# Expert feed-forward rewritten: tokens held stationary for gate and up, hidden activations transposed on the PE before down, weights indexed in fp16 elements, ACT pipeline re-staged

A Trainium2 kernel in raw Bass, reviewed for correctness before it was run.

## The reference

~~~python
import numpy as np
import jax
import jax.numpy as jnp
def _softmax(x, axis=-1):
    return jax.nn.softmax(x, axis=axis)
def _gelu(x):
    return jax.nn.gelu(x, approximate=True)
def _silu(x):
    return jax.nn.silu(x)
def _sigmoid(x):
    return jax.nn.sigmoid(x)
def _layernorm(x, axis=-1, eps=1e-05):
    m = jnp.mean(x, axis=axis, keepdims=True)
    v = jnp.var(x, axis=axis, keepdims=True)
    return (x - m) / jnp.sqrt(v + eps)
def _scatter_add(tgt, idx, src, axis=0):
    return tgt.at[idx].add(src)
def _segment_sum(src, seg, n):
    return jax.ops.segment_sum(src, seg, n)
kernel_name = 'mk_sandwich_d1_jaxref_r4_ddfb4d'
def setup_inputs(seed: int=0):
    np.random.seed(seed)
    _w = jnp.asarray
    def _L0_attn_setup():
        import jax, jax.numpy as jnp
        import numpy as np
        H = 256
        NH = 16
        HD = H // NH
        EPS = 1e-05
        def _attn_block(x, ln_gamma, ln_beta, W_qkv, b_qkv, W_out, b_out):
            B, S, _ = x.shape
            mu = jnp.mean(x, axis=-1, keepdims=True)
            var = jnp.mean(jnp.square(x - mu), axis=-1, keepdims=True)
            xn = (x - mu) / jnp.sqrt(var + EPS) * ln_gamma + ln_beta
            qkv = jnp.einsum('bsh,oh->bso', xn, W_qkv) + b_qkv
            qkv = qkv.reshape(B, S, 3, NH, HD).transpose(2, 0, 3, 1, 4)
            q, k, v = (qkv[0], qkv[1], qkv[2])
            scores = jnp.einsum('bhqd,bhkd->bhqk', q, k) / jnp.sqrt(jnp.asarray(HD, x.dtype))
            probs = jax.nn.softmax(scores, axis=-1)
            ctx = jnp.einsum('bhqk,bhkd->bhqd', probs, v)
            ctx = ctx.transpose(0, 2, 1, 3).reshape(B, S, H)
            out = jnp.einsum('bsh,oh->bso', ctx, W_out) + b_out
            return x + out
        key = jax.random.key(seed)
        ks = jax.random.split(key, 5)
        b_qkv = float(np.sqrt(6.0 / (H + 3 * H)))
        b_out = float(np.sqrt(6.0 / (H + H)))
        return {'hidden_states': jax.random.normal(ks[0], (2, 512, H), dtype=jnp.float32), 'ln_gamma': jnp.ones((H,), jnp.float32), 'ln_beta': jnp.zeros((H,), jnp.float32), 'W_qkv': jax.random.uniform(ks[1], (3 * H, H), jnp.float32, -b_qkv, b_qkv), 'b_qkv': jnp.zeros((3 * H,), jnp.float32), 'W_out': jax.random.uniform(ks[2], (H, H), jnp.float32, -b_out, b_out), 'b_out': jnp.zeros((H,), jnp.float32)}
    _L0_attn_in = _L0_attn_setup()
    def _L0_ffn_setup():
        import jax, jax.numpy as jnp
        import numpy as np
        TOP_K = 2
        key = jax.random.key(seed)
        k1, k2, k3, k4, k5 = jax.random.split(key, 5)
        B, S, D, F, E = (2, 256, 256, 512, 8)
        return {'x': jax.random.normal(k1, (B, S, D), dtype=jnp.float32), 'router_kernel_DE': jax.random.normal(k2, (D, E), dtype=jnp.float32) * 0.02, 'kernel_gating_EDF': jax.random.normal(k3, (E, D, F), dtype=jnp.float32) * 0.02, 'kernel_up_EDF': jax.random.normal(k4, (E, D, F), dtype=jnp.float32) * 0.02, 'kernel_down_EFD': jax.random.normal(k5, (E, F, D), dtype=jnp.float32) * 0.02}
    _L0_ffn_in = _L0_ffn_setup()
    _d = {'L0_attn_hidden_states': _L0_attn_in['hidden_states'], 'L0_attn_ln_gamma': _L0_attn_in['ln_gamma'], 'L0_attn_ln_beta': _L0_attn_in['ln_beta'], 'L0_attn_W_qkv': _L0_attn_in['W_qkv'], 'L0_attn_b_qkv': _L0_attn_in['b_qkv'], 'L0_attn_W_out': _L0_attn_in['W_out'], 'L0_attn_b_out': _L0_attn_in['b_out'], 'L0_ffn_router_kernel_DE': _L0_ffn_in['router_kernel_DE'], 'L0_ffn_kernel_gating_EDF': _L0_ffn_in['kernel_gating_EDF'], 'L0_ffn_kernel_up_EDF': _L0_ffn_in['kernel_up_EDF'], 'L0_ffn_kernel_down_EFD': _L0_ffn_in['kernel_down_EFD']}
    _x0 = _d['L0_attn_hidden_states']
    _d['L0_attn_hidden_states'] = jax.random.normal(jax.random.fold_in(jax.random.key(seed), 1), (16, 512, 256), dtype=_x0.dtype)
    del _x0
    return _d
def reference(L0_attn_hidden_states, L0_attn_ln_gamma, L0_attn_ln_beta, L0_attn_W_qkv, L0_attn_b_qkv, L0_attn_W_out, L0_attn_b_out, L0_ffn_router_kernel_DE, L0_ffn_kernel_gating_EDF, L0_ffn_kernel_up_EDF, L0_ffn_kernel_down_EFD):
    def _L0_attn_ref(hidden_states, ln_gamma, ln_beta, W_qkv, b_qkv, W_out, b_out):
        import jax, jax.numpy as jnp
        import numpy as np
        H = 256
        NH = 16
        HD = H // NH
        EPS = 1e-05
        def _attn_block(x, ln_gamma, ln_beta, W_qkv, b_qkv, W_out, b_out):
            B, S, _ = x.shape
            mu = jnp.mean(x, axis=-1, keepdims=True)
            var = jnp.mean(jnp.square(x - mu), axis=-1, keepdims=True)
            xn = (x - mu) / jnp.sqrt(var + EPS) * ln_gamma + ln_beta
            qkv = jnp.einsum('bsh,oh->bso', xn, W_qkv) + b_qkv
            qkv = qkv.reshape(B, S, 3, NH, HD).transpose(2, 0, 3, 1, 4)
            q, k, v = (qkv[0], qkv[1], qkv[2])
            scores = jnp.einsum('bhqd,bhkd->bhqk', q, k) / jnp.sqrt(jnp.asarray(HD, x.dtype))
            probs = jax.nn.softmax(scores, axis=-1)
            ctx = jnp.einsum('bhqk,bhkd->bhqd', probs, v)
            ctx = ctx.transpose(0, 2, 1, 3).reshape(B, S, H)
            out = jnp.einsum('bsh,oh->bso', ctx, W_out) + b_out
            return x + out
        return _attn_block(hidden_states, ln_gamma, ln_beta, W_qkv, b_qkv, W_out, b_out)
    def _L0_ffn_ref(x, router_kernel_DE, kernel_gating_EDF, kernel_up_EDF, kernel_down_EFD):
        import jax, jax.numpy as jnp
        import numpy as np
        TOP_K = 2
        E = router_kernel_DE.shape[-1]
        x = x.astype(jnp.float32)
        logits_BSE = jnp.einsum('BSD,DE->BSE', x, router_kernel_DE)
        probs_BSE = jax.nn.softmax(logits_BSE.astype(jnp.float32), axis=-1)
        weights_BSK, indices_BSK = jax.lax.top_k(probs_BSE, TOP_K)
        norm_weights_BSK = jax.nn.softmax(weights_BSK, axis=-1)
        one_hot_BSKE = jax.nn.one_hot(indices_BSK, num_classes=E, dtype=x.dtype)
        full_weights_BSE = jnp.sum(one_hot_BSKE * norm_weights_BSK[..., None], axis=2)
        gating_BSEF = jnp.einsum('BSD,EDF->BSEF', x, kernel_gating_EDF)
        act_BSEF = jax.nn.silu(gating_BSEF)
        up_BSEF = jnp.einsum('BSD,EDF->BSEF', x, kernel_up_EDF)
        fuse_BSEF = act_BSEF * up_BSEF
        down_BSED = jnp.einsum('BSEF,EFD->BSED', fuse_BSEF, kernel_down_EFD)
        out_BSD = jnp.einsum('BSED,BSE->BSD', down_BSED, full_weights_BSE)
        return out_BSD.astype(jnp.float32)
    x = L0_attn_hidden_states
    x = x + _layernorm(_L0_attn_ref(_layernorm(x, axis=-1), L0_attn_ln_gamma, L0_attn_ln_beta, L0_attn_W_qkv, L0_attn_b_qkv, L0_attn_W_out, L0_attn_b_out), axis=-1)
    x = x + _layernorm(_L0_ffn_ref(_layernorm(x, axis=-1), L0_ffn_router_kernel_DE, L0_ffn_kernel_gating_EDF, L0_ffn_kernel_up_EDF, L0_ffn_kernel_down_EFD), axis=-1)
    return x
_drawn_inputs = setup_inputs
def setup_inputs(seed=0):
    import zlib
    import numpy as np
    out = dict(_drawn_inputs(seed))
    spreads = {'L0_attn_ln_gamma': (1.0, 0.2),
     'L0_attn_ln_beta': (0.0, 0.1),
     'L0_attn_b_qkv': (0.0, 0.1),
     'L0_attn_b_out': (0.0, 0.1)}
    factors = {}
    for name, (base, spread) in spreads.items():
        noise = np.random.default_rng([zlib.crc32(name.encode()), seed]).standard_normal(out[name].shape)
        drawn = base * np.exp(spread * noise) if base else spread * noise
        out[name] = jnp.asarray(drawn.astype(out[name].dtype))
    for name, factor in factors.items():
        out[name] = (out[name] * factor).astype(out[name].dtype)
    return out
~~~

## The kernel before

This version passed the check below.

Parts that the change does not touch are left out, as marked.

~~~python
from contextlib import ExitStack
import concourse.bass as bass
from concourse import mybir
F32 = mybir.dt.float32
F32R = mybir.dt.float32r
F16 = mybir.dt.float16
I32 = mybir.dt.int32
U8 = mybir.dt.uint8
ALU = mybir.AluOpType
ACT = mybir.ActivationFunctionType
AX_X = mybir.AxisListType.X
P = 128
NH = 16
HD = 16
EPS = 1e-5
G = 4
HG = NH // G
VW = 32
KR = 96
KM = KR + 2
def split3(pe, out, stat_hi, stat_lo, mov_hi, mov_lo):
    n = len(stat_hi)
# ... lines 23 to 31 left out
def prepare_weights(nc, W, w_qkv, b_qkv, w_out, b_out, gamma, beta, xn2_d, table_d, cleared):
    with ExitStack() as ctx:
        def sb(name, shape, dt=F32):
            return ctx.enter_context(nc.sbuf_tensor(name, shape, dt))
        def sem(name):
            return ctx.enter_context(nc.semaphore(name))
# ... lines 38 to 47 left out
        bank = [ctx.enter_context(nc.psum_tensor(f"prep_bank{i}", [P, 512], F32)) for i in range(2)]
# ... lines 49 to 59 left out
        T = xn2_d.shape[0] - P
# ... lines 61 to 66 left out
        with nc.Block() as block:
# ... lines 68 to 109 left out
            def _(pe):
# ... lines 111 to 120 left out
                for c in range(2):
                    last = nc.tensor.matmul(bank[0][:, 0:256], bv_wide[:, c, :], wo_t[:, c, :], start=(c == 0), stop=(c == 1))
                last.then_inc(bo_ready, 1)
            @block.scalar
            def _(act):
                act.wait_ge(loaded, 96)
                for n, (kind, o, c) in enumerate(jobs):
# ... lines 128 to 132 left out
                    else:
                        nc.scalar.activation(wo_t[:, c, cols], bank[n % 2][:, 0:P], ACT.Copy).then_inc(raw_done, 1)
                        nc.scalar.activation(W["wo_hi"][:, c, cols], bank[n % 2][:, 0:P], ACT.Copy).then_inc(hi_done, 1)
            @block.vector
            def _(dve):
                nc.vector.memset(zeros[:], 0.0).then_inc(zeros_ready, 1)
                dve.wait_ge(filler_step, 8)
                nc.vector.tensor_scalar(filler[:, :, :, 2], filler[:, :, :, 2], 511, None, ALU.bitwise_and).then_inc(filler_step, 1)
                nc.vector.tensor_scalar(dest_base[:], dest_base[:], 4, None, ALU.arith_shift_right).then_inc(filler_step, 1)
                dve.wait_ge(filler_step, 10)
                nc.vector.tensor_copy(dest_first[:], dest_base[:]).then_inc(filler_step, 1)
                dve.wait_ge(filler_step, 11)
                nc.vector.tensor_scalar(dest_first[:], dest_first[:], 512.0, float(KE * T), ALU.mult, ALU.add).then_inc(filler_step, 1)
                dve.wait_ge(filler_step, 12)
                nc.vector.tensor_scalar(filler[:, :, :, 2], filler[:, :, :, 2], dest_first[:], None, ALU.add).then_inc(filler_step, 1)
                dve.wait_ge(loaded, 96)
                nc.vector.tensor_tensor(wbeta[:], wq_in[:], beta_rows[:].unsqueeze(1).to_broadcast([P, 6, 256]), ALU.mult).then_inc(bias_step, 1)
# ... lines 150 to 155 left out
                for n, (kind, o, c) in enumerate(jobs):
                    dve.wait_ge(hi_done, n + 1)
                    cols = slice(o * P, (o + 1) * P)
                    if kind == "q":
                        nc.vector.scalar_tensor_tensor(out=W["wq_lo"][:, c, cols], in0=bank[n % 2][:, 0:P],
                                                       scalar=gamma_col[:, c:c + 1], in1=W["wq_hi"][:, c, cols].bitcast(F32),
                                                       op0=ALU.mult, op1=ALU.subtract).then_inc(lo_done, 1)
                    else:
                        nc.vector.tensor_tensor(W["wo_lo"][:, c, cols], bank[n % 2][:, 0:P],
                                                W["wo_hi"][:, c, cols].bitcast(F32), ALU.subtract).then_inc(lo_done, 1)
                dve.wait_ge(bo_ready, 1)
                nc.vector.tensor_tensor(W["bo"][:], bank[0][:, 0:256], bo_rows[:], ALU.add).then_inc(bo_done, 1)
                dve.wait_ge(bo_done, 1)
USES = [
# ... lines 170 to 184 left out
PER = {"mt": 4, "v": 2, "cx": 4, "zt": 2, "cn": 2, "qk": 4, "xt": 2, "out": 2, "lg": 1}
NB = 3
BANK = {(kind, i): n % NB for n, (_, kind, i, _) in enumerate(USES)}
def attention(nc, W, x, y_d, x2_d, xn2_d, lg_d, qk_d, mt_d, router, w_src, w_max):
    B = x.shape[0]
    with ExitStack() as ctx:
        def sb(name, shape, dt=F32):
            return ctx.enter_context(nc.sbuf_tensor("a_" + name, shape, dt))
        def sem(name):
            return ctx.enter_context(nc.semaphore("a_" + name))
# ... lines 195 to 225 left out
        misc = [ctx.enter_context(nc.psum_tensor(f"misc{i}", [P, 512], F32)) for i in range(NB)]
        sm = [ctx.enter_context(nc.psum_tensor(f"sm{i}", [P, 512], F32)) for i in range(2)]
        stp = [ctx.enter_context(nc.psum_tensor(f"stp{i}", [P, 512], F32)) for i in range(2)]
        cacc = ctx.enter_context(nc.psum_tensor("cacc", [P, 512], F32))
# ... lines 230 to 274 left out
        with nc.Block() as block:
# ... lines 276 to 388 left out
            def _(pe):
# ... lines 390 to 443 left out
                def body(b):
                    for s in range(16):
# ... lines 446 to 461 left out
                        if there(b, lag):
# ... lines 463 to 469 left out
                            for h in range(HG):
                                last = te.matmul(cacc[32 * h:32 * h + 32, :], v_aug[:, jq, HG * gq + h, :],
                                                 probs[:, jq % 2, h, :], start=(jq == 0), stop=(jq == 3),
                                                 skip_group_check=True)
                            last.then_inc(pv_done, 1)
                        for slot, kind, i, lag in USES:
                            if slot == s and there(b, lag):
# ... lines 477 to 480 left out
            def _(act):
                sc = nc.scalar
                def extra(b, kind, i, lag):
# ... lines 484 to 487 left out
                    if kind in PER:
                        wait(act, full[kind], PER[kind] * d + i + 1)
                    if kind == "zt":
                        wait(act, full["v"], 2 * d)
                        sc.activation(z_hi[:, i, :], bank[:], ACT.Copy).then_inc(zt_hi, 1)
                    elif kind == "qk":
                        wait(act, qk_w[i // 2], 64 * d)
                        sc.activation(qk_hi[:, i, :], bank[:], ACT.Identity,
                                      bias=W["b_col"][:, (i % 2) * 2 + i // 2:(i % 2) * 2 + i // 2 + 1]).then_inc(qkh, 1)
                    elif kind == "v":
                        wait(act, pv_done, 16 * d + (0 if i else -2))
                        sc.activation(v_aug[:, 2 * i:2 * i + 2, :, 0:HD],
                                      bank[:].rearrange("p (t h d) -> p t h d", t=2, h=NH), ACT.Copy).then_inc(free["v"], 1)
                    elif kind == "ctx":
                        n = 4 * d + i
                        wait(act, pv_done, 4 * (n + 1))
                        wait(act, full["cx"], n - 1)
                        sc.activation(ctx_t[:, i % 2, :], cacc[:], ACT.Copy).then_inc(ctx_evac, 1)
                    elif kind == "cn":
                        wait(act, full["out"], 2 * d)
                        sc.activation(c_hi[:, i, :], bank[:], ACT.Copy).then_inc(cnh, 1)
                    elif kind == "xt":
                        wait(act, full["lg"], d)
                        sc.activation(x_t[:, i, :], bank[:], ACT.Copy).then_inc(free["xt"], 1)
                    elif kind == "lg":
                        wait(act, lg_out, 16 * d)
                        sc.activation(lgt[:], bank[0:8, :], ACT.Copy).then_inc(free["lg"], 1)
                    elif kind == "xn_hi":
                        wait(act, xn2_done, 4 * (d + 1))
                        wait(act, xn2_out, 16 * d)
                        sc.activation(xn_s[:, :, 0, :], xn2[:], ACT.Copy, scale=XS).then_inc(xn_hi, 1)
                    elif kind == "w_load":
                        load_w(i)
                    elif kind == "z":
                        wait(act, y_done, 4 * (d + 1))
                        wait(act, rstd[1], 6 * (d + 1))
                        wait(act, full["zt"], 2 * d)
                        for t in range(4):
                            sc.activation(z[:, t, :], y[:, t, :], ACT.Copy, scale=r2[:, t:t + 1]).then_inc(z_done, 1)
                def load_w(n):
                    if n < 12:
# ... lines 529 to 539 left out
                def body(b):
                    for s in range(16):
# ... lines 542 to 544 left out
                        for r in range(4):
                            if there(b, 0):
# ... lines 547 to 549 left out
                                wait(act, st_full, 4 * q + r + 1)
                                sc.activation(probs[:, j % 2, r, :], stp[r % 2][:], ACT.Exp, scale=HD ** -0.5).then_inc(exp_done, 1)
                            if r == 0:
                                for kind, i, lag in extras.get(s, []):
# ... lines 554 to 556 left out
            def _(dve):
# ... lines 558 to 565 left out
                def normal(k, dst, src, done):
                    for t in range(4):
                        ve.tensor_scalar(dst[:, t, :], src[:, t, :], st[k][:, t, 0:1], rs[k][:, t:t + 1],
                                         ALU.subtract, ALU.mult).then_inc(done, 1)
                def extra(b, kind, i, lag):
                    if not there(b, lag):
# ... lines 572 to 575 left out
                    if kind == "mt":
                        wait(dve, full["mt"], n + 1)
                        wait(dve, mt_w, 16 * (n - 1))
                        ve.tensor_scalar(mt[:, i % 2, 0, :], bank[0:16, 0:P], -1.0, None, ALU.mult).then_inc(mth, 1)
                        wait(dve, mth, n + 1)
                        ve.scalar_tensor_tensor(out=mt[:, i % 2, 1, :], in0=bank[0:16, 0:P], scalar=-1.0,
                                                in1=mt[:, i % 2, 0, :].bitcast(F32), op0=ALU.mult,
                                                op1=ALU.subtract).then_inc(free["mt"], 1)
                    elif kind == "cx":
                        wait(dve, full["cx"], n + 1)
                        wait(dve, full["cn"], 2 * d)
                        v = bank[:].rearrange("p (t h d) -> p t h d", t=4, h=HG)
                        ve.reciprocal(rsum[:].rearrange("p (t h) -> p t h", t=4), v[:, :, :, HD]).then_inc(recip, 1)
# ... lines 589 to 593 left out
                    elif kind == "zt":
                        wait(dve, zt_hi, 2 * d + i + 1)
                        ve.tensor_tensor(z_lo[:, i, :], bank[:], z_hi[:, i, :].bitcast(F32), ALU.subtract).then_inc(free["zt"], 1)
                    elif kind == "cn":
                        wait(dve, cnh, 2 * d + i + 1)
                        ve.tensor_tensor(c_lo[:, i, :], bank[:], c_hi[:, i, :].bitcast(F32), ALU.subtract).then_inc(free["cn"], 1)
                    elif kind == "qk":
                        wait(dve, qkh, n + 1)
                        col = (i % 2) * 2 + i // 2
                        ve.scalar_tensor_tensor(out=qk_lo[:, i, :], in0=bank[:], scalar=W["b_col"][:, col:col + 1],
                                                in1=qk_hi[:, i, :].bitcast(F32), op0=ALU.add,
                                                op1=ALU.subtract).then_inc(free["qk"], 1)
                    elif kind == "out":
                        wait(dve, full["out"], 2 * d + i + 1)
                        wait(dve, yp_done, d + 1)
                        wait(dve, x2_done, d)
# ... lines 610 to 620 left out
                    elif kind == "xn2":
                        wait(dve, rstd[4], 2 * (d + 1))
                        wait(dve, full["xt"], 2 * d)
                        wait(dve, xn_lo, d)
                        normal(4, xn2, x2, xn2_done)
                    elif kind == "xn_lo":
                        wait(dve, xn_hi, d + 1)
                        ve.scalar_tensor_tensor(out=xn_s[:, :, 1, :], in0=xn2[:], scalar=XS, in1=xn_s[:, :, 0, :],
                                                op0=ALU.mult, op1=ALU.subtract).then_inc(xn_lo, 1)
                    elif kind == "stats1":
                        wait(dve, x_in, 16 * (d + 1))
# ... lines 632 to 646 left out
                def body(b):
                    for s in range(16):
# ... lines 649 to 653 left out
                        for r in range(4):
                            if there(b, int(g >= 2)):
                                if j == 0 and r == 0:
                                    wait(dve, full["mt"], 4 * da + ga - 1)
                                wait(dve, sm_full, 64 * da + 16 * ga + 4 * j + r + 1)
                                ve.reduce_max(mx[:, ga % 2, 4 * j + r:4 * j + r + 1], sm[r % 2][:], AX_X).then_inc(max_done[r % 2], 1)
# ... lines 660 to 663 left out
def shared(nc, ctx):
    def sb(name, shape, dt=F32):
        return ctx.enter_context(nc.sbuf_tensor(name, shape, dt))
    return {
        "wq_hi": sb("wq_hi", [P, 2, 768], F32R), "wq_lo": sb("wq_lo", [P, 2, 768], F32R),
        "wo_hi": sb("wo_hi", [P, 2, 256], F32R), "wo_lo": sb("wo_lo", [P, 2, 256], F32R),
        "b_col": sb("b_col", [P, 6]), "bo": sb("bo", [P, 256]),
        "v_aug": sb("v_aug", [P, 4, NH, VW]),
        "q_st": sb("q_st", [KM, G, HG, 512], F32R), "k_st": sb("k_st", [KM, G, HG, 512], F32R),
    }
E = 8
F = 512
KE = 2
WB = 3 * 1024 * 2
XS = 1024.0
U = 8
UP = 4
def tiles_of(T):
    n = KE * T // P + E - 1
    return -(-n // U) * U
def region(T):
    return -(-(T // P + E) // 16) * 16 * P
def route(nc, R, lg_d, table_d, T, w_loader, cleared):
    NT = T // P
    RT = region(T)
    with ExitStack() as ctx:
        def sb(name, shape, dt=F32):
            return ctx.enter_context(nc.sbuf_tensor("r_" + name, shape, dt))
        def sem(name):
            return ctx.enter_context(nc.semaphore("r_" + name))
# ... lines 694 to 714 left out
        bank = [ctx.enter_context(nc.psum_tensor(f"r_bank{i}", [P, 512], F32)) for i in range(3)]
        lg_in, const, turned = sem("lg_in"), sem("const"), sem("turned")
        step = sem("step")
        exp_in, exp_out = sem("exp_in"), sem("exp_out")
        hot_ready, counted = sem("hot_ready"), sem("counted")
        slots_ready, scattered = sem("slots_ready"), sem("scattered")
        w_in, w_hi, w_lo = sem("w_in"), sem("w_hi"), sem("w_lo")
        pay_clear, wm_turned, wm_diag, wm_wide, scaled = sem("pay_clear"), sem("wm_turned"), sem("wm_diag"), sem("wm_wide"), sem("scaled")
        wm = sb("wm", [P, 3])
        wm_col = sb("wm_col", [3, 1])
        diag = sb("diag", [3, 3])
        sbank = ctx.enter_context(nc.psum_tensor("r_sbank", [P, 512], F32))
        w_src, raw = w_loader
        parts = [(e, k) for e in range(E) for k in range(3)]
        def part_of(which, e, k):
            return R[which][:, e * WB + k * 2048:e * WB + (k + 1) * 2048].bitcast(F16)
        with nc.Block() as block:
            @block.sync
            def _(sp):
                sp.dma_start(lgs[:], lg_d).then_inc(lg_in, 16)
                for n, (e, k) in enumerate(parts):
                    if n >= 3:
                        sp.wait_ge(w_lo, n - 2)
                    if n:
                        sp.wait_ge(w_in, 16 * n)
                    sp.dma_start(raw[:, n % 3, :].rearrange("p (c f) -> p c f", c=2 if k < 2 else 4), w_src[k][e]).then_inc(w_in, 16)
            @block.gpsimd
            def _(pool):
# ... lines 743 to 764 left out
                for t in range(NT):
                    for k in range(KE):
                        pool.indirect_dma_start(table_d, bass.IndirectOffsetOnAxis(ap=slot_i[:, t, k:k + 1], axis=0),
                                                pay[:, t, k, :], None).then_inc(scattered, 16)
                pool.wait_ge(scattered, 16 * NT * KE)
            @block.tensor
            def _(pe):
# ... lines 772 to 777 left out
                for t in range(NT):
                    last = nc.tensor.transpose(bank[0][:, t * E:(t + 1) * E], lgs[:, t * P:(t + 1) * P], R["ident"][0:E, 0:E])
                last.then_inc(turned, 1)
                pe.wait_ge(hot_ready, 1)
                pe.wait_ge(const, 3)
# ... lines 783 to 786 left out
            def _(act):
                def split_hi(n):
                    e, k = parts[n]
                    act.wait_ge(w_in, 16 * (n + 1))
                    nc.scalar.activation(part_of("hi", e, k), raw[:, n % 3, :], ACT.Copy, scale=R["w_scale"][:, k:k + 1]).then_inc(w_hi, 1)
                act.wait_ge(scaled, 1)
                act.wait_ge(exp_in, 1)
# ... lines 794 to 801 left out
            def _(dve):
# ... lines 803 to 812 left out
                def split_lo(n):
                    e, k = parts[n]
                    dve.wait_ge(w_hi, n + 1)
                    ve.scalar_tensor_tensor(out=part_of("lo", e, k), in0=raw[:, n % 3, :], scalar=R["w_scale"][:, k:k + 1],
                                            in1=part_of("hi", e, k), op0=ALU.mult, op1=ALU.subtract).then_inc(w_lo, 1)
                chain(ve.reduce_max(wm[:], R["w_max"][:].rearrange("p (k n) -> p k n", k=3), AX_X))
                ve.tensor_scalar(wm[:], wm[:], 2.0 ** -100, None, ALU.max).then_inc(wm_diag, 1)
                dve.wait_ge(wm_turned, 1)
                chain(ve.reduce_max(wm_col[:], sbank[0:3, 0:P], AX_X))
                ve.tensor_scalar(diag[:], R["ident"][0:3, 0:3], wm_col[:], None, ALU.mult).then_inc(wm_diag, 1)
                dve.wait_ge(wm_wide, 1)
                chain(ve.tensor_copy(wm[:], sbank[:, P:P + 3]))
# ... lines 825 to 832 left out
                chain(ve.tensor_tensor(R["y_scale2"][:], R["y_scale"][:], R["y_scale"][:], ALU.mult))
                ve.tensor_scalar(inv[:], inv[:], 2.0 ** 13, None, ALU.mult).then_inc(scaled, 1)
                dve.wait_ge(const, 10)
                chain(ve.tensor_copy(iota[:], iota_i[:]))
                dve.wait_ge(turned, 1)
                chain(ve.tensor_copy(logits[:].rearrange("p t e -> p (t e)"), bank[0][:, 0:NT * E]))
                chain(ve.reduce_max(col["m"][:], logits[:], AX_X))
                ve.tensor_tensor(work[:], logits[:], wide(col["m"][:]), ALU.subtract).then_inc(exp_in, 1)
                dve.wait_ge(exp_out, 1)
                chain(ve.reduce_sum(col["s"][:], prob[:], AX_X))
# ... lines 843 to 852 left out
                ve.tensor_tensor(both[:], hot[0][:], hot[1][:], ALU.add).then_inc(hot_ready, 1)
                ve.tensor_tensor(col["s"][:], col["p1"][:], col["p0"][:], ALU.subtract).then_inc(exp_in, 1)
                for n in range(4):
                    split_lo(n)
# ... lines 857 to 882 left out
                chain(ve.tensor_copy(ntile[:], cnt_i[:]))
                chain(ve.memset(tb[:, 0:1], 0.0))
                for e in range(1, E):
                    chain(ve.tensor_tensor(tb[:, e:e + 1], tb[:, e - 1:e], ntile[:, e - 1:e], ALU.add))
                chain(ve.tensor_scalar(jump[:], ntile[:], float(-P), float(RT), ALU.mult, ALU.add))
                chain(ve.memset(e_f[:], 0.0))
                it = iota[:, 2 * E:]
                chain(ve.tensor_scalar(off_f[:], it, float(P), None, ALU.mult))
                for e in range(1, E):
                    chain(ve.scalar_tensor_tensor(out=e_f[:], in0=it, scalar=tb[:, e:e + 1], in1=e_f[:], op0=ALU.is_ge, op1=ALU.add))
                    chain(ve.tensor_scalar(tmp_f[:], it, tb[:, e:e + 1], jump[:, e - 1:e], ALU.is_ge, ALU.mult))
                    chain(ve.tensor_tensor(off_f[:], off_f[:], tmp_f[:], ALU.add))
                chain(ve.tensor_scalar(R["tile_e"][:], e_f[:], float(WB), None, ALU.mult))
                chain(ve.tensor_copy(R["tile_off"][:], off_f[:]))
                for n in range(4, len(parts)):
                    split_lo(n)
                dve.wait_ge(w_lo, len(parts))
def experts(nc, R, table_d, xn2_d, pair_d, T):
    NTL = tiles_of(T)
    RT = region(T)
    with ExitStack() as ctx:
        def sb(name, shape, dt=F32):
            return ctx.enter_context(nc.sbuf_tensor("e_" + name, shape, dt))
        def sem(name):
            return ctx.enter_context(nc.semaphore("e_" + name))
        pair = sb("pair", [P, U, 4], I32)
        xg = sb("xg", [P, 4, 512], F16)
        x_t = sb("x_t", [P, 2, 512], F16)
        sg = sb("sg", [P, 2, F])
        h = sb("h", [P, 2, F])
        h_hi, h_lo = sb("h_hi", [P, 2, F], F16), sb("h_lo", [P, 2, F], F16)
        yw = sb("yw", [P, 4, 256])
        ident16 = sb("ident16", [P, P], F16)
        ps_x = [ctx.enter_context(nc.psum_tensor(f"ps_x{i}", [P, 512], F16)) for i in range(2)]
        ps_g = [ctx.enter_context(nc.psum_tensor(f"ps_g{i}", [P, 512], F32)) for i in range(2)]
        ps_u = [ctx.enter_context(nc.psum_tensor(f"ps_u{i}", [P, 512], F32)) for i in range(2)]
        ps_y = [ctx.enter_context(nc.psum_tensor(f"ps_y{i}", [P, 512], F32)) for i in range(2)]
        pair_in = [sem(f"pair_in{k}") for k in range(U)]
        x_in, stored = [sem(f"x_in{k}") for k in range(4)], [sem(f"stored{k}") for k in range(4)]
        xt_full, xt_free = sem("xt_full"), sem("xt_free")
        g_full, u_full, sg_done, h_done = sem("g_full"), sem("u_full"), sem("sg_done"), sem("h_done")
        passed, ident_done = sem("passed"), sem("ident_done")
        hh, hl = sem("hh"), sem("hl")
        y_full, yw_done = sem("y_full"), sem("yw_done")
        def wait(eng, s, value):
            if not (isinstance(value, int) and value <= 0):
                eng.wait_ge(s, value)
        def steps(eng, body):
            for k in range(U):
                body(k, k, 0)
            with eng.Fori(1, NTL // U - 1) as o:
                for k in range(U):
                    body(o * U + k, k, o)
            for k in range(U):
                body(NTL - U + k, k, NTL // U - 1)
        def no(i, past):
            return isinstance(i, int) and not 0 <= past < NTL
        with nc.Block() as block:
            @block.sync
            def _(sp):
                def body(i, k, o):
                    off = sp.value_load(R["tile_off"][0:1, bass.ds(i, 1)], min_val=0, max_val=E * RT - P)
                    wait(sp, stored[k % 4], 16 * (2 * o + k // 4 - 1))
                    sp.dma_start(pair[:, k, :], table_d[bass.ds(off, P), :]).then_inc(pair_in[k], 16)
                steps(sp, body)
            @block.gpsimd
            def _(pool):
                def gather(i, k, o):
# ... lines 951 to 953 left out
                    pool.indirect_dma_start(xg[:, k % 4, :], None, xn2_d,
                                            bass.IndirectOffsetOnAxis(ap=pair[:, k, 0:1], axis=0)).then_inc(x_in[k % 4], 16)
                def body(o):
                    i = o * U
                    for k in range(U):
# ... lines 959 to 962 left out
                        pool.indirect_dma_start(pair_d, bass.IndirectOffsetOnAxis(ap=pair[:, k, 2:3], axis=0),
                                                yw[:, k % 4, :], None).then_inc(stored[k % 4], 16)
                for k in range(3):
                    gather(k, k, 0)
                body(0)
                with pool.Fori(1, NTL // U - 1) as o:
                    body(o)
                body(NTL // U - 1)
                for k in range(4):
                    pool.wait_ge(stored[k], 16 * NTL // 4)
            @block.tensor
            def _(pe):
                te = nc.tensor
                def x_turn(i, k, o):
                    pe.wait_ge(x_in[k], 16 * (o + 1))
                    wait(pe, xt_free, i - 1)
                    for c in range(4):
                        last = te.transpose(ps_x[k % 2][:, c * P:(c + 1) * P], xg[:, k, c * P:(c + 1) * P], ident16[:])
                    last.then_inc(xt_full, 1)
                def weight(part, e, which, cols):
                    return R[part][:, bass.ds(e + 2 * (which * 1024 + cols.start), 2 * (cols.stop - cols.start))].bitcast(F16)
                def up(i, k):
                    e = pe.value_load(R["tile_e"][0:1, bass.ds(i, 1)], min_val=0, max_val=(E - 1) * WB)
                    pe.wait_ge(xt_free, i + 1)
                    for which, (ps, full, used) in enumerate(((ps_g, g_full, sg_done), (ps_u, u_full, h_done))):
                        wait(pe, used, i - 1)
                        for f in range(F // P):
                            out = ps[k % 2][:, f * P:(f + 1) * P]
                            for c in range(2):
                                x_hi, x_lo = (x_t[:, k % 2, (2 * a + c) * P:(2 * a + c + 1) * P] for a in range(2))
                                cols = slice(c * F + f * P, c * F + (f + 1) * P)
                                te.matmul(out, weight("hi", e, which, cols), x_hi, start=(c == 0), stop=False)
                                te.matmul(out, weight("hi", e, which, cols), x_lo, start=False, stop=False)
                                last = te.matmul(out, weight("lo", e, which, cols), x_hi, start=False, stop=(c == 1))
                        last.then_inc(full, 1)
                def down(i, k):
                    e = pe.value_load(R["tile_e"][0:1, bass.ds(i, 1)], min_val=0, max_val=(E - 1) * WB)
                    pe.wait_ge(hl, i + 1)
                    wait(pe, yw_done, i - 1)
                    out = ps_y[k % 2][:, 0:256]
                    for c in range(4):
                        hh_, hl_ = h_hi[:, k % 2, c * P:(c + 1) * P], h_lo[:, k % 2, c * P:(c + 1) * P]
                        cols = slice(c * 256, (c + 1) * 256)
                        te.matmul(out, hh_, weight("hi", e, 2, cols), start=(c == 0), stop=False)
                        te.matmul(out, hh_, weight("lo", e, 2, cols), start=False, stop=False)
                        last = te.matmul(out, hl_, weight("hi", e, 2, cols), start=False, stop=(c == 3))
                    last.then_inc(y_full, 1)
                def body(o):
                    i = o * UP
                    for k in range(UP):
                        if not no(i, i + k + 1 if isinstance(i, int) else 0):
                            x_turn(i + k + 1, (k + 1) % UP, o + (k + 1) // UP)
                        up(i + k, k)
                        if not no(i, i + k - 1 if isinstance(i, int) else 0):
                            down(i + k - 1, (k - 1) % UP)
                pe.wait_ge(ident_done, 1)
                x_turn(0, 0, 0)
                body(0)
                with pe.Fori(1, NTL // UP - 1) as o:
                    body(o)
                body(NTL // UP - 1)
                down(NTL - 1, UP - 1)
            @block.scalar
            def _(act):
                sc = nc.scalar
                def x_copy(i, k):
                    act.wait_ge(xt_full, i + 1)
                    wait(act, u_full, i - 1)
                    sc.activation(x_t[:, k % 2, :], ps_x[k % 2][:], ACT.Copy).then_inc(xt_free, 1)
                def weighted(i, k, o):
                    act.wait_ge(y_full, i + 1)
                    wait(act, stored[k % 4], 16 * (2 * o + k // 4))
                    sc.activation(yw[:, k % 4, :], ps_y[k % 2][:, 0:256], ACT.Copy,
                                  scale=pair[:, k, 1:2].bitcast(F32)).then_inc(yw_done, 1)
                def body(i, k, o):
                    if not no(i, i + 1 if isinstance(i, int) else 0):
                        x_copy(i + 1, (k + 1) % U)
                    act.wait_ge(g_full, i + 1)
                    wait(act, h_done, i - 1)
                    sc.activation(sg[:, k % 2, :], ps_g[k % 2][:], ACT.Silu, scale=R["g_scale"][:]).then_inc(sg_done, 1)
                    act.wait_ge(h_done, i + 1)
                    wait(act, y_full, i - 1)
                    sc.activation(h_hi[:, k % 2, :], h[:, k % 2, :], ACT.Copy).then_inc(hh, 1)
                    if not no(i, i - 1 if isinstance(i, int) else 0):
                        weighted(i - 1, (k - 1) % U, o if k else o - 1)
                x_copy(0, 0)
                steps(act, body)
                weighted(NTL - 1, U - 1, NTL // U - 1)
            @block.vector
            def _(dve):
                ve = nc.vector
                ve.tensor_copy(ident16[:], R["ident"][:]).then_inc(ident_done, 1)
                def body(i, k, o):
                    dve.wait_ge(u_full, i + 1)
                    dve.wait_ge(sg_done, i + 1)
                    wait(dve, hl, i - 1)
                    ve.scalar_tensor_tensor(out=h[:, k % 2, :], in0=ps_u[k % 2][:], scalar=R["u_scale"][:], in1=sg[:, k % 2, :],
                                            op0=ALU.mult, op1=ALU.mult).then_inc(h_done, 1)
                    dve.wait_ge(hh, i + 1)
                    ve.tensor_tensor(h_lo[:, k % 2, :], h[:, k % 2, :], h_hi[:, k % 2, :], ALU.subtract).then_inc(hl, 1)
                steps(dve, body)
def finish(nc, R, pair_d, x2_d, out, T):
    N, D = T // 512, 3
    with ExitStack() as ctx:
        def sb(name, shape, dt=F32):
            return ctx.enter_context(nc.sbuf_tensor("f_" + name, shape, dt))
        def sem(name):
            return ctx.enter_context(nc.semaphore("f_" + name))
        acc, xs = sb("acc", [P, D, KE, 4, 256]), sb("xs", [P, D, 4, 256])
        s, o = sb("s", [P, 2, 4, 256]), sb("o", [P, 2, 4, 256])
        raw, st, rs = sb("raw", [P, 2, 4, 6]), sb("st", [P, 2, 4, 2]), sb("rs", [P, 2, 4])
        nb = sb("nb", [P, 2, 4])
        acc_in, xs_in = [sem(f"acc_in{k}") for k in range(D)], [sem(f"xs_in{k}") for k in range(D)]
# ... lines 1076 to 1080 left out
        with nc.Block() as block:
# ... lines 1082 to 1092 left out
            def _(pool):
                def rstd_of(i):
# ... lines 1095 to 1101 left out
                    pool.wait_ge(rstd, 3 * i + 2)
                    nc.gpsimd.tensor_scalar(r_, r_, R["y_scale"][:], None, ALU.mult).then_inc(rstd, 1)
                def total(i):
                    pool.wait_ge(normed, 4 * (i + 1))
# ... lines 1106 to 1149 left out
def build(nc, x, gamma, beta, w_qkv, b_qkv, w_out, b_out, router, w_gate, w_up, w_down, out):
    B, S, H = x.shape
    T = B * S
    RT = region(T)
    def dram(name, shape, dt=F32):
        return nc.dram_tensor(name, shape, dt).ap()
# ... lines 1156 to 1161 left out
    with ExitStack() as outer:
        def sb(name, shape, dt=F32):
            return outer.enter_context(nc.sbuf_tensor(name, shape, dt))
# ... lines 1165 to 1167 left out
        cleared = outer.enter_context(nc.semaphore("cleared"))
        with ExitStack() as ctx:
            W = shared(nc, ctx)
            W["ident"], W["neg_half"] = ident, neg_half
            prepare_weights(nc, W, w_qkv, b_qkv, w_out, b_out, gamma, beta, xn2_d, table_d, cleared)
            attention(nc, W, x, y_d, x2_d, xn2_d, lg_d, qk_d, mt_d, router, w_src, w_max)
        with ExitStack() as ctx:
            def sc(name, shape, dt=F32):
                return ctx.enter_context(nc.sbuf_tensor(name, shape, dt))
            R = {"ident": ident, "neg_half": neg_half, "w_max": w_max,
                 "w_scale": sc("w_scale", [P, 3]), "g_scale": sc("g_scale", [P, 1]), "u_scale": sc("u_scale", [P, 1]),
                 "y_scale": sc("y_scale", [P, 1]), "y_scale2": sc("y_scale2", [P, 1]),
                 "hi": sc("we_hi", [P, E * WB], U8), "lo": sc("we_lo", [P, E * WB], U8),
                 "tile_e": sc("tile_e", [P, tiles_of(T)], I32), "tile_off": sc("tile_off", [P, tiles_of(T)], I32)}
            with ExitStack() as inner:
                raw = inner.enter_context(nc.sbuf_tensor("we_raw", [P, 3, 1024], F32))
                route(nc, R, lg_d, table_d, T, (w_src, raw), (cleared, clears(T) * 16))
            experts(nc, R, table_d, xn2_d, pair_d, T)
            finish(nc, R, pair_d, x2_d, out, T)
_INS = ["hidden_states", "ln_gamma", "ln_beta", "W_qkv", "b_qkv", "W_out", "b_out"]
_NAMES = ["L0_attn_" + n for n in _INS] + ["L0_ffn_router_kernel_DE", "L0_ffn_kernel_gating_EDF",
                                          "L0_ffn_kernel_up_EDF", "L0_ffn_kernel_down_EFD"]
def kernel(**inputs):
    import numpy as _np
    import concourse.bacc as _bacc
# ... lines 1193 to 1196 left out
    for name in _NAMES:
        a = _np.ascontiguousarray(inputs[name])
        arrays[f"in_{name}"] = a
        args.append(nc.dram_tensor(f"in_{name}", a.shape, _mybir.dt.from_np(a.dtype), kind="ExternalInput").ap())
    x = args[0]
    out = nc.dram_tensor("out", [x.shape[0] * x.shape[1], x.shape[2]], _mybir.dt.float32, kind="ExternalOutput").ap()
# ... lines 1203 to 1207 left out
~~~

## The change

The gate and up projections now hold the token tile stationary and stream 512 weight columns per matmul, so each projection takes six wide matmuls instead of twenty-four narrow ones. The hidden tile therefore comes out token-major. It is split into fp16 high and low parts, turned by eight PE transposes into one PSUM bank, and copied to SBUF by the Vector engine for the down projection. The scalar engine's work is re-staged so that the high split runs one tile late and the weighted output two tiles late. Expert weights become plain fp16 tensors indexed in elements.

~~~diff
--- before.py
+++ after.py
@@ -4,9 +4,8 @@
 F32 = mybir.dt.float32
 F32R = mybir.dt.float32r
 F16 = mybir.dt.float16
 I32 = mybir.dt.int32
-U8 = mybir.dt.uint8
 ALU = mybir.AluOpType
 ACT = mybir.ActivationFunctionType
 AX_X = mybir.AxisListType.X
 P = 128
@@ -673,9 +672,9 @@
     }
 E = 8
 F = 512
 KE = 2
-WB = 3 * 1024 * 2
+WE = 3 * 1024
 XS = 1024.0
 U = 8
 UP = 4
 def tiles_of(T):
@@ -726,9 +725,9 @@
         sbank = ctx.enter_context(nc.psum_tensor("r_sbank", [P, 512], F32))
         w_src, raw = w_loader
         parts = [(e, k) for e in range(E) for k in range(3)]
         def part_of(which, e, k):
-            return R[which][:, e * WB + k * 2048:e * WB + (k + 1) * 2048].bitcast(F16)
+            return R[which][:, e * WE + k * 1024:e * WE + (k + 1) * 1024]
         with nc.Block() as block:
             @block.sync
             def _(sp):
                 sp.dma_start(lgs[:], lg_d).then_inc(lg_in, 16)
@@ -891,9 +890,9 @@
                 for e in range(1, E):
                     chain(ve.scalar_tensor_tensor(out=e_f[:], in0=it, scalar=tb[:, e:e + 1], in1=e_f[:], op0=ALU.is_ge, op1=ALU.add))
                     chain(ve.tensor_scalar(tmp_f[:], it, tb[:, e:e + 1], jump[:, e - 1:e], ALU.is_ge, ALU.mult))
                     chain(ve.tensor_tensor(off_f[:], off_f[:], tmp_f[:], ALU.add))
-                chain(ve.tensor_scalar(R["tile_e"][:], e_f[:], float(WB), None, ALU.mult))
+                chain(ve.tensor_scalar(R["tile_e"][:], e_f[:], float(WE), None, ALU.mult))
                 chain(ve.tensor_copy(R["tile_off"][:], off_f[:]))
                 for n in range(4, len(parts)):
                     split_lo(n)
                 dve.wait_ge(w_lo, len(parts))
@@ -909,21 +908,23 @@
         xg = sb("xg", [P, 4, 512], F16)
         x_t = sb("x_t", [P, 2, 512], F16)
         sg = sb("sg", [P, 2, F])
         h = sb("h", [P, 2, F])
-        h_hi, h_lo = sb("h_hi", [P, 2, F], F16), sb("h_lo", [P, 2, F], F16)
+        h_s = sb("h_s", [P, 2, 2, F], F16)
+        h_t = sb("h_t", [P, 2, 2, F], F16)
         yw = sb("yw", [P, 4, 256])
         ident16 = sb("ident16", [P, P], F16)
-        ps_x = [ctx.enter_context(nc.psum_tensor(f"ps_x{i}", [P, 512], F16)) for i in range(2)]
+        ps_x = ctx.enter_context(nc.psum_tensor("ps_x", [P, 2, 512], F16))
+        ps_h = ctx.enter_context(nc.psum_tensor("ps_h", [P, 2 * F], F16))
         ps_g = [ctx.enter_context(nc.psum_tensor(f"ps_g{i}", [P, 512], F32)) for i in range(2)]
         ps_u = [ctx.enter_context(nc.psum_tensor(f"ps_u{i}", [P, 512], F32)) for i in range(2)]
         ps_y = [ctx.enter_context(nc.psum_tensor(f"ps_y{i}", [P, 512], F32)) for i in range(2)]
         pair_in = [sem(f"pair_in{k}") for k in range(U)]
         x_in, stored = [sem(f"x_in{k}") for k in range(4)], [sem(f"stored{k}") for k in range(4)]
         xt_full, xt_free = sem("xt_full"), sem("xt_free")
         g_full, u_full, sg_done, h_done = sem("g_full"), sem("u_full"), sem("sg_done"), sem("h_done")
         passed, ident_done = sem("passed"), sem("ident_done")
-        hh, hl = sem("hh"), sem("hl")
+        h_hi, h_lo, ht_full, ht_done = sem("h_hi"), sem("h_lo"), sem("ht_full"), sem("ht_done")
         y_full, yw_done = sem("y_full"), sem("yw_done")
         def wait(eng, s, value):
             if not (isinstance(value, int) and value <= 0):
                 eng.wait_ge(s, value)
@@ -974,94 +975,112 @@
             def _(pe):
                 te = nc.tensor
                 def x_turn(i, k, o):
                     pe.wait_ge(x_in[k], 16 * (o + 1))
-                    wait(pe, xt_free, i - 1)
+                    wait(pe, xt_free, i)
                     for c in range(4):
-                        last = te.transpose(ps_x[k % 2][:, c * P:(c + 1) * P], xg[:, k, c * P:(c + 1) * P], ident16[:])
+                        last = te.transpose(ps_x[:, k % 2, c * P:(c + 1) * P], xg[:, k, c * P:(c + 1) * P], ident16[:])
                     last.then_inc(xt_full, 1)
                 def weight(part, e, which, cols):
-                    return R[part][:, bass.ds(e + 2 * (which * 1024 + cols.start), 2 * (cols.stop - cols.start))].bitcast(F16)
-                def up(i, k):
-                    e = pe.value_load(R["tile_e"][0:1, bass.ds(i, 1)], min_val=0, max_val=(E - 1) * WB)
-                    pe.wait_ge(xt_free, i + 1)
-                    for which, (ps, full, used) in enumerate(((ps_g, g_full, sg_done), (ps_u, u_full, h_done))):
-                        wait(pe, used, i - 1)
-                        for f in range(F // P):
-                            out = ps[k % 2][:, f * P:(f + 1) * P]
-                            for c in range(2):
-                                x_hi, x_lo = (x_t[:, k % 2, (2 * a + c) * P:(2 * a + c + 1) * P] for a in range(2))
-                                cols = slice(c * F + f * P, c * F + (f + 1) * P)
-                                te.matmul(out, weight("hi", e, which, cols), x_hi, start=(c == 0), stop=False)
-                                te.matmul(out, weight("hi", e, which, cols), x_lo, start=False, stop=False)
-                                last = te.matmul(out, weight("lo", e, which, cols), x_hi, start=False, stop=(c == 1))
-                        last.then_inc(full, 1)
+                    return R[part][:, bass.ds(e + (which * 1024 + cols.start), cols.stop - cols.start)]
+                def project(i, k, e, which, ps, full, used):
+                    wait(pe, used, i - 1)
+                    out = ps[k % 2][:]
+                    for c in range(2):
+                        x_hi, x_lo = (x_t[:, k % 2, (2 * a + c) * P:(2 * a + c + 1) * P] for a in range(2))
+                        cols = slice(c * F, (c + 1) * F)
+                        te.matmul(out, x_hi, weight("hi", e, which, cols), start=(c == 0), stop=False)
+                        te.matmul(out, x_lo, weight("hi", e, which, cols), start=False, stop=False)
+                        last = te.matmul(out, x_hi, weight("lo", e, which, cols), start=False, stop=(c == 1))
+                    last.then_inc(full, 1)
+                def h_turn(i, k):
+                    pe.wait_ge(h_lo, i + 1)
+                    wait(pe, ht_done, i)
+                    for a in range(2):
+                        for c in range(4):
+                            last = te.transpose(ps_h[:, a * F + c * P:a * F + (c + 1) * P], h_s[:, k % 2, a, c * P:(c + 1) * P], ident16[:])
+                    last.then_inc(ht_full, 1)
                 def down(i, k):
-                    e = pe.value_load(R["tile_e"][0:1, bass.ds(i, 1)], min_val=0, max_val=(E - 1) * WB)
-                    pe.wait_ge(hl, i + 1)
+                    e = pe.value_load(R["tile_e"][0:1, bass.ds(i, 1)], min_val=0, max_val=(E - 1) * WE)
+                    pe.wait_ge(ht_done, i + 1)
                     wait(pe, yw_done, i - 1)
                     out = ps_y[k % 2][:, 0:256]
                     for c in range(4):
-                        hh_, hl_ = h_hi[:, k % 2, c * P:(c + 1) * P], h_lo[:, k % 2, c * P:(c + 1) * P]
+                        hh_, hl_ = (h_t[:, k % 2, a, c * P:(c + 1) * P] for a in range(2))
                         cols = slice(c * 256, (c + 1) * 256)
                         te.matmul(out, hh_, weight("hi", e, 2, cols), start=(c == 0), stop=False)
-                        te.matmul(out, hh_, weight("lo", e, 2, cols), start=False, stop=False)
-                        last = te.matmul(out, hl_, weight("hi", e, 2, cols), start=False, stop=(c == 3))
+                        te.matmul(out, hl_, weight("hi", e, 2, cols), start=False, stop=False)
+                        last = te.matmul(out, hh_, weight("lo", e, 2, cols), start=False, stop=(c == 3))
                     last.then_inc(y_full, 1)
                 def body(o):
                     i = o * UP
                     for k in range(UP):
+                        past = not no(i, i + k - 1 if isinstance(i, int) else 0)
                         if not no(i, i + k + 1 if isinstance(i, int) else 0):
                             x_turn(i + k + 1, (k + 1) % UP, o + (k + 1) // UP)
-                        up(i + k, k)
-                        if not no(i, i + k - 1 if isinstance(i, int) else 0):
+                        e = pe.value_load(R["tile_e"][0:1, bass.ds(i + k, 1)], min_val=0, max_val=(E - 1) * WE)
+                        pe.wait_ge(xt_free, i + k + 1)
+                        project(i + k, k, e, 0, ps_g, g_full, sg_done)
+                        if past:
+                            h_turn(i + k - 1, (k - 1) % UP)
+                        project(i + k, k, e, 1, ps_u, u_full, h_done)
+                        if past:
                             down(i + k - 1, (k - 1) % UP)
                 pe.wait_ge(ident_done, 1)
                 x_turn(0, 0, 0)
                 body(0)
                 with pe.Fori(1, NTL // UP - 1) as o:
                     body(o)
                 body(NTL // UP - 1)
+                h_turn(NTL - 1, UP - 1)
                 down(NTL - 1, UP - 1)
             @block.scalar
             def _(act):
                 sc = nc.scalar
                 def x_copy(i, k):
                     act.wait_ge(xt_full, i + 1)
                     wait(act, u_full, i - 1)
-                    sc.activation(x_t[:, k % 2, :], ps_x[k % 2][:], ACT.Copy).then_inc(xt_free, 1)
+                    sc.activation(x_t[:, k % 2, :], ps_x[:, k % 2, :], ACT.Copy).then_inc(xt_free, 1)
                 def weighted(i, k, o):
                     act.wait_ge(y_full, i + 1)
                     wait(act, stored[k % 4], 16 * (2 * o + k // 4))
                     sc.activation(yw[:, k % 4, :], ps_y[k % 2][:, 0:256], ACT.Copy,
                                   scale=pair[:, k, 1:2].bitcast(F32)).then_inc(yw_done, 1)
+                def high(i, k):
+                    act.wait_ge(h_done, i + 1)
+                    wait(act, ht_full, i - 1)
+                    sc.activation(h_s[:, k % 2, 0, :], h[:, k % 2, :], ACT.Copy).then_inc(h_hi, 1)
                 def body(i, k, o):
+                    if not no(i, i - 1 if isinstance(i, int) else 0):
+                        high(i - 1, (k - 1) % U)
+                    if not no(i, i - 2 if isinstance(i, int) else 0):
+                        weighted(i - 2, (k - 2) % U, o if k >= 2 else o - 1)
                     if not no(i, i + 1 if isinstance(i, int) else 0):
                         x_copy(i + 1, (k + 1) % U)
                     act.wait_ge(g_full, i + 1)
                     wait(act, h_done, i - 1)
                     sc.activation(sg[:, k % 2, :], ps_g[k % 2][:], ACT.Silu, scale=R["g_scale"][:]).then_inc(sg_done, 1)
-                    act.wait_ge(h_done, i + 1)
-                    wait(act, y_full, i - 1)
-                    sc.activation(h_hi[:, k % 2, :], h[:, k % 2, :], ACT.Copy).then_inc(hh, 1)
-                    if not no(i, i - 1 if isinstance(i, int) else 0):
-                        weighted(i - 1, (k - 1) % U, o if k else o - 1)
                 x_copy(0, 0)
                 steps(act, body)
-                weighted(NTL - 1, U - 1, NTL // U - 1)
+                high(NTL - 1, U - 1)
+                for k in (U - 2, U - 1):
+                    weighted(NTL - U + k, k, NTL // U - 1)
             @block.vector
             def _(dve):
                 ve = nc.vector
                 ve.tensor_copy(ident16[:], R["ident"][:]).then_inc(ident_done, 1)
-                def body(i, k, o):
+                def hidden(i, k):
                     dve.wait_ge(u_full, i + 1)
                     dve.wait_ge(sg_done, i + 1)
-                    wait(dve, hl, i - 1)
+                    wait(dve, h_lo, i - 1)
                     ve.scalar_tensor_tensor(out=h[:, k % 2, :], in0=ps_u[k % 2][:], scalar=R["u_scale"][:], in1=sg[:, k % 2, :],
                                             op0=ALU.mult, op1=ALU.mult).then_inc(h_done, 1)
-                    dve.wait_ge(hh, i + 1)
-                    ve.tensor_tensor(h_lo[:, k % 2, :], h[:, k % 2, :], h_hi[:, k % 2, :], ALU.subtract).then_inc(hl, 1)
-                steps(dve, body)
+                    dve.wait_ge(h_hi, i + 1)
+                    ve.tensor_tensor(h_s[:, k % 2, 1, :], h[:, k % 2, :], h_s[:, k % 2, 0, :], ALU.subtract).then_inc(h_lo, 1)
+                    dve.wait_ge(ht_full, i + 1)
+                    wait(dve, y_full, i - 1)
+                    ve.tensor_copy(h_t[:, k % 2, :, :].rearrange("p a f -> p (a f)"), ps_h[:]).then_inc(ht_done, 1)
+                steps(dve, lambda i, k, o: hidden(i, k))
 def finish(nc, R, pair_d, x2_d, out, T):
     N, D = T // 512, 3
     with ExitStack() as ctx:
         def sb(name, shape, dt=F32):
@@ -1176,9 +1195,9 @@
                 return ctx.enter_context(nc.sbuf_tensor(name, shape, dt))
             R = {"ident": ident, "neg_half": neg_half, "w_max": w_max,
                  "w_scale": sc("w_scale", [P, 3]), "g_scale": sc("g_scale", [P, 1]), "u_scale": sc("u_scale", [P, 1]),
                  "y_scale": sc("y_scale", [P, 1]), "y_scale2": sc("y_scale2", [P, 1]),
-                 "hi": sc("we_hi", [P, E * WB], U8), "lo": sc("we_lo", [P, E * WB], U8),
+                 "hi": sc("we_hi", [P, E * WE], F16), "lo": sc("we_lo", [P, E * WE], F16),
                  "tile_e": sc("tile_e", [P, tiles_of(T)], I32), "tile_off": sc("tile_off", [P, tiles_of(T)], I32)}
             with ExitStack() as inner:
                 raw = inner.enter_context(nc.sbuf_tensor("we_raw", [P, 3, 1024], F32))
                 route(nc, R, lg_d, table_d, T, (w_src, raw), (cleared, clears(T) * 16))
~~~

## The check

The check is the build for the chip, then a run in the instruction-level simulator with its race detector on. The run must end, and the outputs must be finite and agree with the reference within bounds. The ways it can end:

A. it passes
B. a data race: two accesses to the same memory (SBUF, PSUM or DRAM) that nothing orders, a PSUM bank conflict among them
C. a semaphore race: a wait that different increments can meet, or an increment or clear that is not ordered with a wait and can change what the wait sees
D. deadlock or hang: instructions wait on each other for ever, whether the build finds the cycle, the simulator stops, or the run times out
E. NaN or inf turns up in an output or on the way
F. wrong values: finite, but they differ from the reference by more than the check allows
G. a read of memory that was never written or still holds another tile's data, or an access out of bounds
H. the build refuses the kernel: no space, an operand or instruction that the hardware rules do not allow, or a check of the builder such as low-precision accumulation
I. the chip stops the program with an error

## The review, before the run

Notation: tile `i`. Each semaphore named here is incremented by one engine, once per tile.

**PSUM space.** `ps_x` [P,2,512] fp16 and `ps_h` [P,1024] fp16 are 2 KiB each. With two banks each of `ps_g`, `ps_u` and `ps_y` the total is exactly eight. The pools of `route` and `attention` are closed by then.

**`ps_x`, both halves now in one bank.** This is the first collision suspect. The PE could write one half while ACT reads the other. The wait was tightened to `wait(pe, xt_free, i)`, so `x_turn(i)` follows `x_copy(0..i-1)`. `x_copy(i)` waits `xt_full >= i+1`, and `x_turn(i+1)` cannot start until that copy ends. There is no overlap.

**`ps_h`, single buffered.** `h_turn(i)` waits `ht_done >= i`, so copy `i-1` is finished. The DVE copy waits `ht_full >= i+1`. Safe.

**`h_s`.** `high(i)` overwrites the half that `h_turn(i-2)` read; `wait(act, ht_full, i - 1)` covers it. That turn itself waited on `h_lo`, so the DVE's read of the high part is ordered too. The low half is rewritten by the DVE after it has already waited `ht_full >= i` in the previous trip.

**`h_t`.** Copy `i` waits `y_full >= i-1`, so `down(i-2)` is done. `down(i)` waits `ht_done >= i+1`.

**`h`, `sg`, `x_t`, `ps_g`, `ps_u`, `ps_y`.** The distance-two waits are `h_lo`, `h_done`, `u_full`, `sg_done`, `h_done` and `yw_done`. Each has value `i-1` and means tile `i-2` finished.

**Deadlock, the place deserving least trust.** Order per tile:
- PE: `x_turn(i+1)`, gate(i), `h_turn(i-1)`, up(i), `down(i-1)`.
- ACT: `high(i-1)`, `weighted(i-2)`, `x_copy(i+1)`, Silu(i).
- DVE: h(i), low(i), copy(i).

`h_turn(i-1)` needs low(i-1), hence `high(i-1)`, which is first in ACT's trip `i`. That needs h(i-1), hence up(i-1) from PE trip `i-1` and Silu(i-1) from ACT trip `i-1`. h(i-1) also needs copy(i-2), whose turn is in PE trip `i-1` ahead of up(i-1). `x_turn(i+1)` needs `x_copy(i)` from ACT trip `i-1`, which needs `x_turn(i)` and up(i-2). `weighted(i-2)` needs `down(i-2)` from PE trip `i-1`. With the DVE's low(i-1) and copy(i-1) counted in trip `i`, every dependency points to an earlier trip or earlier in the same one.

Tiles 0 to 2 by hand: `xt_full` and `xt_free` alternate, `h_hi` reaches 1 at the head of ACT trip 1, `ht_full` 1 in PE trip 1, and `yw_done` 1 in ACT trip 2.

The gather loop keeps its lead. `weighted(i)` needs PE work only through trip `i+1`, hence gather `i+2`, which Pool issues before it waits for tile `i`. Part of that Pool code is not shown, but the change leaves it alone.

**Tail and counts.** NTL = 136, divisible by 8 and 4. After the loops come `high(NTL-1)`, weighted for NTL-2 and NTL-1, then `h_turn` and `down` for the last tile. All counters reach 136. For `k = 0`, `weighted(i-2)` uses slot 6 with `o-1` and waits `16*(2*(o-1)+1)`, which is the number of earlier users of that `yw` slot. For `k = 1`, slot 7 works the same way.

**Shapes and indices.** `te.matmul(out, x_hi, weight(...))` gives [token, F], one start and one stop over a full bank of 512 fp32. Weight columns `c*F..(c+1)*F` match the old layout. Highest index: 7·3072 + 2048 + 1024 = 24576 = E·WE. `tile_e` values are at most 21504, exact in fp32. Every visible `WB` and `U8` use is gone.

**Transpose.** fp16 in, fp16 out, unit step. The PSUM skill page says such transposes overwrite and never accumulate, so eight in one bank are fine. Chunk `c` of `h_t` holds f on partitions and tokens on columns, as `down` expects.

**Scales and numerics.** `g_scale` and `u_scale` must be uniform over partitions; they already served f-major partitions and come from a broadcast. The three split products are unchanged.

**SBUF.** About 4 KiB more per partition, beside 96 KiB of weights.

Chances: A 0.89, B 0.03, C 0.01, D 0.02, E 0.005, F 0.015, G 0.005, H 0.02, I 0.005.
Forecast: A

## The result

The version passed the check.

## An earlier try

An earlier version of this change failed with a data race:

~~~text
PsumBankConflict: PSUM bank conflict (core 0): PE WRITE(ps_x) and the earlier Activation READ(ps_x) both use PSUM bank 0, partitions 0-31, and nothing orders them: the earlier instruction is Activation instruction #1447 and engine PE is only synchronized with Activation instructions through #1446. Two engines may not access one 2048-byte PSUM bank within the same 32-partition quadrant at the same time, reads included and whether or not their bytes overlap (here partitions 0-127 on Activation and 0-127 on PE): the bank is one single-ported RAM per partition and the hardware does not arbitrate. On trn2 the NEFF runs to completion and NRT reports TRAINIUM_NC_ERROR_TYPE_PSUM_COLLISION (NRT_EXEC_COMPLETED_WITH_ERR, code 1004), a colliding read can return corrupted data and a colliding Activation or DVE write is mostly dropped; measured for every pairing of a PE write, an Activation read or write and a DVE read or write in one block, clean across quadrants and across banks. Order the two with a semaphore wait, or put them on different banks. (neuron-cc's scheduler fences such pairs, in a pass concourse does not run; Tile serializes the accesses to each PSUM bank.)
[cut]
~~~

From that version to this one:

~~~diff
--- before.py
+++ after.py
@@ -970,19 +970,19 @@
                     body(o)
                 body(NTL // U - 1)
                 for k in range(4):
                     pool.wait_ge(stored[k], 16 * NTL // 4)
             @block.tensor
             def _(pe):
                 te = nc.tensor
                 def x_turn(i, k, o):
                     pe.wait_ge(x_in[k], 16 * (o + 1))
-                    wait(pe, xt_free, i - 1)
+                    wait(pe, xt_free, i)
                     for c in range(4):
                         last = te.transpose(ps_x[:, k % 2, c * P:(c + 1) * P], xg[:, k, c * P:(c + 1) * P], ident16[:])
                     last.then_inc(xt_full, 1)
                 def weight(part, e, which, cols):
                     return R[part][:, bass.ds(e + (which * 1024 + cols.start), cols.stop - cols.start)]
                 def project(i, k, e, which, ps, full, used):
                     wait(pe, used, i - 1)
                     out = ps[k % 2][:]
                     for c in range(2):
~~~

## Why

**`ps_x`: the place the earlier try decides.** The change puts both fp16 halves into one tensor, `psum_tensor("ps_x", [P, 2, 512], F16)`. That is 2 x 512 x 2 = 2048 bytes per partition, exactly one bank. With the old wait, ACT can read half `k % 2` while the PE turns the next tile into the other half, so disjoint bytes no longer suffice.

The earlier try kept `wait(pe, xt_free, i - 1)`. That value frees only the same half: copy `i-2` is finished, copy `i-1` may still run. For tile 1 the value is 0, and the helper emits no wait at all for an integer that is not positive. The tool named a PE write and an Activation read of `ps_x` in bank 0. The PE was synchronised with Activation exactly one instruction short, through #1446 instead of #1447. It does not name the tile.

With `wait(pe, xt_free, i)`, `x_turn(i)` follows copies 0 to `i-1`. In the other direction, `x_copy` waits `xt_full` at `i + 1`, and the PE does not start turn `i+1` until that copy has ended. The shown diff between the tries changes only this line, and the result went from bank conflict to pass.

The value `i + 1` would hang (not run). In code order, `x_turn(0)` would wait for `xt_free` 1 before its transposes. `x_copy(0)`, which supplies that increment, waits for the `xt_full` that those transposes give.

**`ps_h`, one bank with no second buffer.** `h_turn(i)` waits `ht_done` at `i`, so the DVE copy of tile `i-1` is over. The copy waits `ht_full` at `i + 1`. By the code this reuse is ordered more than once. `pe.wait_ge(h_lo, i + 1)` also implies copy `i-1`, because the DVE issues `h`, low, copy for one tile before the low part of the next. No run shows whether either wait could be dropped.

**`x_t`.** Gate and up both read it. `x_copy(i)` waits `u_full` at `i - 1`, and up is the later of the two in PE order, so gate is covered as well. A wait on `g_full` would not cover up by itself. The wait for `xt_full` at `i + 1` orders it as well, because `x_turn(i)` comes after up(i-2) in PE order (not run without the `u_full` wait).

**`h_s` and `h_t`.** `high(i)` waits `ht_full` at `i - 1`. The DVE copy waits `y_full` at `i - 1`, so `down(i-2)` has left that slot of `h_t`.

**Order without a cycle.** On the PE, trip `i` is `x_turn(i+1)`, gate(i), `h_turn(i-1)`, up(i), `down(i-1)`. On ACT it is `high(i-1)`, `weighted(i-2)`, `x_copy(i+1)`, Silu(i). `h_turn(i-1)` needs `high(i-1)`, which stands first in ACT's trip and needs up and Silu of the trip before. The run ended, so no cycle formed, including through the Pool lines that are left out.

**Indices and layout.** Storage is in fp16 elements, and `tile_e` is scaled by `float(WE)`. The last weight ends at 7 x 3072 + 3072 = 24576 = `E * WE`. Had the offsets stayed at the old 6144 bytes per expert, expert 4 would start at 24576, past the end (not run). Chunk `c` of `h_t` has hidden units on partitions and tokens on columns, the layout `down` used before.

**Scales.** `w_scale` is applied on the contraction partition, so only a value equal on every partition can be undone afterwards. Moving tokens onto the partitions of `ps_g` and `ps_u` therefore leaves `g_scale` and `u_scale` valid.

**Not settled.** The pass gives no error size, so the numeric margin is unknown. Apart from the `xt_free` line, no run weakens or removes a wait, so which of them are necessary is argued from code only.

## On a chip

No run on a chip is shown, so speed and the actual overlap of the engines remain open. The earlier tool message and the Trainium skill's page "PSUM — Partial Sum Buffer" agree that the chip does not arbitrate same-bank accesses and reports status 1004. The detector found no such pair in this version, but that rests on the simulator alone.

## The review in hindsight

The forecast was right, and the deciding step is the paragraph headed "`ps_x`, both halves now in one bank". It treated the shared bank, not the shared bytes, as the hazard, and checked the wait value against it: "`x_turn(i)` follows `x_copy(0..i-1)`". That is exactly the line on which the earlier try failed.

The stated order of trust was mixed. The review called deadlock "the place deserving least trust", yet its chances put a data race (0.03) above deadlock (0.02). The only failure on record came from the `ps_x` wait, which is correct at one value only. Both places were worked through, so the verdict did not suffer.

One wording is loose. For `k = 0` it says "`weighted(i-2)` uses slot 6" and then speaks of "that `yw` slot". Slot 6 is the `pair` slot. The `yw` slot and the `stored` semaphore are `k % 4`, which is 2. The value it checked, `16*(2*(o-1)+1)`, is the right one for slot 2.

The `ps_h` paragraph could have added that the `h_lo` wait already orders the reuse through DVE program order.

## What to carry to other kernels

When two PSUM buffers are merged into one bank, recompute every wait that was written for double buffering, because the unit of conflict is the 2 KiB bank and quadrant and not the half. Where both halves lie in the same quadrants and nothing else orders the last copy and the new write, a wait that means "the copy two tiles back is done" must become "the last copy is done". Write down the value for the first tiles too, since a helper that skips non-positive values may emit no wait at all.
